# A change to a kernel

A Trainium2 kernel in Tile. Each change is traced through the code before it is run; then its result is given, and at the end why.

## The inputs

From the reference program:

~~~python
kernel_name = 'mk_conv_attn_hybrid_d4_conv_nchw96_8ba86c'
~~~

The reference program's inputs, by name, type and shape:

~~~text
x: float32 [4, 96, 64, 64]
L0_conv_ln_g: float32 [2, 96]
L0_conv_ln_b: float32 [2, 96]
L0_conv_in_w: float32 [2, 96, 384]
L0_conv_conv_w: float32 [2, 192, 4]
L0_conv_conv_b: float32 [2, 192]
L0_conv_xproj_w: float32 [2, 192, 38]
L0_conv_dt_w: float32 [2, 6, 192]
L0_conv_dt_b: float32 [2, 192]
L0_conv_A_log: float32 [2, 192, 16]
L0_conv_Dp: float32 [2, 192]
L0_conv_out_w: float32 [2, 192, 96]
L0_conv_gp_w: float32 [96, 96]
L0_conv_gp_b: float32 [96]
L0_conv_fus_w: float32 [96, 192]
L0_conv_fus_b: float32 [96]
L0_conv_bn_g: float32 [96]
L0_conv_bn_b: float32 [96]
L1_conv_conv_w: float32 [96, 1, 7, 7]
L1_conv_conv_b: float32 [96]
L1_conv_ln_g: float32 [96]
L1_conv_ln_b: float32 [96]
L1_conv_w1: float32 [96, 384]
L1_conv_b1: float32 [384]
L1_conv_w2: float32 [384, 96]
L1_conv_b2: float32 [96]
L1_conv_layer_scale: float32 [96, 1, 1]
L2_attn_Wqkv: float32 [96, 288]
L2_attn_bqkv: float32 [288]
L2_attn_Wff: float32 [96, 96]
L2_attn_bff: float32 [96]
L2_ffn_W1: float32 [384, 96]
L2_ffn_b1: float32 [384]
L2_ffn_W2: float32 [96, 384]
L2_ffn_b2: float32 [96]
L3_attn_w1: float32 [192, 96]
L3_attn_bn1_gamma: float32 [192]
L3_attn_bn1_beta: float32 [192]
L3_attn_bn1_mean: float32 [192]
L3_attn_bn1_var: float32 [192]
L3_attn_r: float32 [192, 192]
L3_attn_i: float32 [192, 192]
L3_attn_rb: float32 [192]
L3_attn_ib: float32 [192]
L3_attn_w2: float32 [96, 192]
L3_attn_bn2_gamma: float32 [96]
L3_attn_bn2_beta: float32 [96]
L3_attn_bn2_mean: float32 [96]
L3_attn_bn2_var: float32 [96]
L3_ffn_W1: float32 [384, 96]
L3_ffn_b1: float32 [384]
L3_ffn_W2: float32 [96, 384]
L3_ffn_b2: float32 [96]
~~~

## The kernel

This version passes the check below. Parts that the changes do not touch are left out, as marked.

~~~python
from contextlib import ExitStack
import numpy as np
import concourse.bass as bass
import concourse.tile as tile
from concourse import mybir
from concourse.masks import make_identity
F32 = mybir.dt.float32
F16 = mybir.dt.float16
F8 = mybir.dt.float8e5
BF16 = mybir.dt.bfloat16
AF = mybir.ActivationFunctionType
ALU = mybir.AluOpType
PSUM = bass.MemoryType.PSUM
DRAM = bass.MemoryType.DRAM
B, C, HW, L = 4, 96, 64, 4096
NT = B * L
T = 1024
NSC = L // T
MB = 512
EPS = 1e-5
DIN, NST, DTR = 192, 16, 6
HID = 384
# ... lines 23 to 26 left out
for _name, _w in (
    [(f"{k}{i}", w) for i in range(2) for k, w in (("ln_g", 1), ("ln_b", 1))]
    + [("gp_b", 1), ("fus_b", 1), ("bn_g", 1), ("bn_b", 1)]
    + [("c_b", 1), ("c_ln_g", 1), ("c_ln_b", 1), ("c_b2", 1), ("c_ls", 1)]
    + [("bff", 1), ("f2_b2", 1), ("f3_b2", 1), ("g2", 1), ("be2", 1), ("m2", 1), ("v2", 1)]
):
    V96[_name] = (_n, _w)
    _n += _w
# ... lines 35 to 41 stand in the diff
class Net:
    def __init__(self, tc, ins, out):
        self.tc, self.nc, self.ins, self.out = tc, tc.nc, ins, out
    def v(self, name, j=0, w=1):
        a = V96[name][0] + j
        return self.vec[:, a : a + w]
    def v128(self, name, j=0, w=1):
        a = V128[name][0] + j
        return self.vec128[:, a : a + w]
    def rsqrt(self, pool, src, name):
        nc = self.nc
        p, n = src.shape
# ... lines 54 to 57 left out
    def consts(self, ctx):
        tc, nc, ins = self.tc, self.nc, self.ins
        pool = ctx.enter_context(tc.tile_pool(name="const", bufs=1))
# ... lines 61 to 69 left out
        self.ident = pool.tile([128, 128], F32, name="ident")
        make_identity(nc, self.ident)
        self.center = pool.tile([C, C], F32, name="center")
        nc.vector.tensor_scalar_add(self.center, self.ident[:C, :C], -1.0 / C)
# ... lines 74 to 76 left out
    def layer0(self, dram, scratch):
        tc, nc, ins = self.tc, self.nc, self.ins
        x_in = ins["x"]
        with ExitStack() as ctx:
# ... lines 81 to 87 stand in the diff
                t = pool.tile(shape, dtype, name=name)
                nc.sync.dma_start(t, ins[name])
                return t
            def small(rows, cols):
                return psum.tile([128, MB], F32, name="w_ps", tag="ps")[:rows, :cols]
            w_x = cp.tile([C + 1, 2, 4, DIN], F32, name="w_x")
# ... lines 94 to 107 stand in the diff
            fbias = cp.tile([C, B], F32, name="fbias")
            pooled = cp.tile([C, B * NSC], F32, name="pooled")
            with tc.tile_pool(name="l0s", bufs=1) as wk:
                in_w = load(wk, "in_w", [C, 2, HID])
                nc.scalar.activation(nega, self.v128("A", 0, 48), AF.Exp)
                nc.vector.tensor_scalar_mul(nega, nega, -1.0)
                row = load(wk, "conv_rows", [1, 2 * 4 * DIN])
                one = wk.tile([1, C + 1], F32, name="one")
                nc.vector.memset(one, 1.0)
                rows = wk.tile([C + 1, 2 * 4 * DIN], F32, name="conv_taps")
                for a in range(0, 2 * 4 * DIN, MB):
                    ps = small(C + 1, MB)
                    nc.tensor.matmul(ps, one, row[:, a : a + MB], start=True, stop=True)
                    nc.scalar.copy(rows[:, a : a + MB], ps)
                rows = rows.rearrange("p (i k d) -> p i k d", i=2, k=4)
                bias = wk.tile([C + 1, 2, DIN], F32, name="conv_bias")
                nc.sync.dma_start(bias[C:], ins["conv_bias"])
                aug = wk.tile([C, C + 1], F32, name="aug")
                for i in range(2):
                    nc.vector.tensor_scalar_mul(aug[:, :C], self.ident[:C, :C], self.v(f"ln_g{i}"))
                    nc.vector.tensor_copy(aug[:, C:], self.v(f"ln_b{i}"))
                    ps = small(C + 1, HID)
                    nc.tensor.matmul(ps, aug, in_w[:, i], start=True, stop=True)
                    for k in range(4):
# ... lines 132 to 146 stand in the diff
            n = cp.tile([C + 1, T + 3], F32, name="n")
            nc.vector.memset(n[C:], 1.0)
            dbl = cp.tile([97 + DTR, T], F32, name="dbl")
            nc.vector.memset(dbl[C:], 1.0)
            r3s = [cp.tile([C, T], BF16, name=f"r3{k}") for k in range(2)]
            for r3 in r3s:
                nc.vector.memset(r3, 0.0)
            xd = dram.tile([C, B, T], F32, name="xd")
            halves = [slice(a, a + MB) for a in range(0, T, MB)]
            AHEAD = 3
            def tile_ps(rows=C):
                return psum.tile([128, MB], F32, name="ps", tag="ps")[:rows]
            def mm(ps, w, rhs, start=True, stop=True, shift=0, **kw):
# ... lines 160 to 190 stand in the diff
                for b in range(B):
                    for s in range(NSC):
                        xt = wk.tile([128, T + 1], F32, name="gp_x", tag="hs", bufs=9)[:C, :T]
                        nc.sync.dma_start(xt, x_in[b, :, s * T : (s + 1) * T])
# ... lines 195 to 197 left out
                pool4 = cp.tile([C, B], F32, name="pool4")
# ... lines 199 to 201 left out
                gp = cp.tile([C, B], F32, name="gp")
# ... lines 203 to 205 left out
                nc.tensor.matmul(ps, fus[:, 1, :], gp, start=True, stop=True)
# ... lines 207 to 212 left out
            def first_stage(k):
                b, s, i = items[k]
                m = made[k]
                steps = {}
                def at_slot(t):
                    def keep(f):
                        steps.setdefault(t - 24, []).append(f)
                    return keep
                @at_slot(-10)
# ... lines 222 to 227 left out
                @at_slot(-6)
                def _():
                    m["ps"] = [tile_ps(), tile_ps()]
                    for at, ps in zip(halves, m["ps"]):
                        nc.tensor.matmul(ps, self.center, m["xn"][:, at], start=True, stop=True)
                @at_slot(-5)
                def _():
                    m["sq"] = wk.tile([C, T], F32, name="sq", tag="sq")
                    for at, ps in zip(halves, m["ps"]):
                        nc.scalar.activation(m["sq"][:, at], ps, AF.Square)
                        nc.scalar.copy(n[:C, 3 + at.start : 3 + at.stop], ps)
                @at_slot(-4)
                def _():
                    m["ps"] = [tile_ps(), tile_ps()]
                    for at, ps in zip(halves, m["ps"]):
                        nc.tensor.matmul(ps, self.ones, m["sq"][:, at], start=True, stop=True)
                @at_slot(-3)
# ... lines 245 to 248 left out
                @at_slot(-2)
                def _():
                    for at, ps in zip(halves, m["ps"]):
                        x = n[:C, 3 + at.start : 3 + at.stop]
# ... lines 253 to 287 stand in the diff
                        nc.scalar.copy(dbl[:nb, at], ps[:nb])
                    cd = m["cd"] = dram.tile([2 * NST, T], F32, name="cd", tag="cd", bufs=2)
                    nc.sync.dma_start(cd, dbl[: 2 * NST])
                def less(r):
                    for at, ps in zip(halves, m["ps"]):
                        nc.tensor.matmul(ps[:C], part[:, r], r3[:, at], start=False, stop=True, skip_group_check=True)
                def next_part(r):
                    rows = slice(32 * r + 32, 32 * r + 64)
# ... lines 296 to 350 stand in the diff
                for s4 in range(4):
                    nc.sync.dma_start(
                        t[32 * s4 : 32 * s4 + 32], made["cd"][row + s4 : row + s4 + 1].to_broadcast([32, T])
# ... lines 354 to 380 stand in the diff
                mm(x, sel_b[:, order[t][1], :], made[k]["r3"])
                u = psum_x.tile([128, T], F32, name="u", tag="xu")
                return x, u
            def exp(m):
                k, t = divmod(m, NTL)
                h, g, j = order[t]
                col = items[k][2] * 24 + column(t)
# ... lines 388 to 391 left out
                made[k]["da", t] = da
                nc.scalar.activation(da, made[k]["dd", h, j], AF.Exp, scale=nega[:, col : col + 1])
            def times_b(m):
                k, t = divmod(m, NTL)
                h, g, j = order[t]
                u = made[k]["u", t] = wk.tile([128, T], F32, name="up", tag="up", bufs=2)
                nc.gpsimd.tensor_mul(u, made[k]["ud", h, j], made[k]["brep", g])
            def scan(m, x, u):
                k, t = divmod(m, NTL)
                b, s, i = items[k]
                h, g, j = order[t]
                if on_pool(m):
                    u = made[k].pop(("u", t))
                else:
                    nc.vector.tensor_mul(u, made[k]["ud", h, j], x)
                hs = made[k]["hs", t] = wk.tile([128, T + 1], F32, name="hs", tag="hs", bufs=9)
                col = column(t)
                st = state[:, b, i, col : col + 1]
                nc.vector.tensor_tensor_scan(hs[:, 1:], made[k].pop(("da", t)), u, 0.0 if s == 0 else st, ALU.mult, ALU.add)
            def times_c(m):
                k, t = divmod(m, NTL)
                hs = made[k]["hs", t]
                nc.gpsimd.tensor_mul(hs[:, :T], hs[:, 1:], made[k]["crep", order[t][1]])
            def keep_state(m):
                k, t = divmod(m, NTL)
                b, s, i = items[k]
# ... lines 418 to 456 stand in the diff
                        nc.scalar.activation(o[:, at], ps, AF.Identity, bias=fbias[:, b : b + 1])
# ... lines 458 to 481 stand in the diff
                    if 1 <= m <= last:
# ... lines 483 to 507 stand in the diff
                            f()
                    if m in (-20, -17, -14, -11, 3, 5):
                        next(gp)
            mv = cp.tile([C, 2], F32, name="mv")
            nc.vector.bn_aggr(mv, self.stats)
            r = self.rsqrt(cp, mv[:, 1:2], "bn_r")
            nc.vector.tensor_mul(self.osc, r, self.v("bn_g"))
            nc.vector.tensor_mul(r, mv[:, 0:1], self.osc)
            nc.vector.tensor_sub(self.osh, self.v("bn_b"), r)
    def consts2(self, wk, small):
        tc, nc, ins = self.tc, self.nc, self.ins
        pool = self.pool2
        def load(name, shape, dtype=F32):
            t = pool.tile(shape, dtype, name=name)
            nc.sync.dma_start(t, ins[name])
            return t
        self.c_w1 = load("c_w1", [C, HID])
        self.c_w2 = load("c_w2", [128, 3, C])
        self.c_b1 = pool.tile([128, 3], F32, name="c_b1s")
        ps = small(128, 4)
# ... lines 528 to 531 left out
        nc.vector.tensor_add(self.c_b1, self.v128("c_b1", 0, 3), ps[:, :3])
# ... lines 533 to 539 left out
        self.wkv = load("wkv", [C + 1, 2 * C])
        self.wqt = load("wqt", [C, C + 1])
        self.wff = load("wff", [C, C])
        self.mask = load("mask", [C, C])
        self.ffn = {}
        for k in ("f2", "f3"):
            a = wk.tile([C, HID], F32, name="w1raw", tag="raww1")
            nc.sync.dma_start(a, ins[f"{k}_w1"])
            w1 = pool.tile([C, HID], F8, name=f"{k}w1q")
            nc.vector.tensor_copy(w1, a, saturate=False)
# ... lines 550 to 555 left out
            for b, src in ((b1, self.v128(f"{k}_b1", 0, 3)), (b2, self.v(f"{k}_b2"))):
                q = wk.tile(list(b.shape), F8, name="bq", tag=f"bq{b.shape[0]}{k}")
                nc.vector.tensor_copy(q, src, saturate=False)
                nc.vector.tensor_copy(b, q)
            self.ffn[k] = (w1, w2, b1, b2)
        self.a_w1 = load("a_w1", [C + 1, NF])
        rows = wk.tile([C + 1, 4, NF], F32, name="bn1_rows")
        nc.sync.dma_start(rows, ins["bn1_rows"].partition_broadcast(C + 1))
        s1 = wk.tile([C + 1, NF], F32, name="bn1_s")
        nc.scalar.activation(s1, rows[:, 3, :], AF.Sqrt, bias=self.eps[: C + 1])
        nc.vector.reciprocal(s1, s1)
        nc.vector.tensor_mul(s1, s1, rows[:, 0, :])
        nc.vector.tensor_mul(self.a_w1[:C], self.a_w1[:C], s1[:C])
        shift = wk.tile([C + 1, NF], F32, name="bn1_b")
        nc.vector.tensor_mul(shift, s1, rows[:, 2, :])
        nc.vector.tensor_sub(self.a_w1[C:], rows[C:, 1, :], shift[C:])
# ... lines 572 to 590 left out
    def layer1(self, scratch, t):
# ... lines 592 to 595 left out
        with ExitStack() as ctx:
# ... lines 597 to 599 left out
            with (
                tc.manual_schedule(engines=engines),
                tc.tile_pool(name="l1a", bufs=1) as wk,
                tc.tile_pool(name="l1ap", bufs=1, space=PSUM) as psum,
            ):
                for at in (slice(0, 2), slice(NR + 2, NR + 4)):
                    nc.gpsimd.memset(xt[:, :, :, at], 0.0)
                def tokens(b, s):
# ... lines 608 to 635 left out
                def load(g):
                    w = wk.tile([128, GC, 4, 128], F32, name="band", tag="band", bufs=3)
                    nc.sync.dma_start(w, ins["band"][g])
                    return w
# ... lines 640 to 669 left out
            psum = ctx.enter_context(tc.tile_pool(name="l1p", bufs=1, space=PSUM))
            acc, sq, xc, g = {}, {}, {}, {}
# ... lines 672 to 678 left out
            def centered(i):
# ... lines 680 to 683 left out
                xc[i] = wk.tile([C, MB], F32, name="xc", tag="xc", bufs=9)
# ... lines 685 to 699 left out
            def out(i):
                ps = psum.tile([C, MB], F32, name="m_ps", tag="m")
                for m in range(3):
                    nc.tensor.matmul(ps, self.c_w2[:, m, :], g[i][:, m, :], start=m == 0, stop=m == 2)
                g.pop(i)
                td = t[:, i * MB : (i + 1) * MB]
                nc.vector.scalar_tensor_tensor(td, ps, self.c_b2, td, ALU.add, ALU.add)
# ... lines 707 to 727 left out
    def norm_steps(self, t, wk, psum):
        nc = self.nc
        xc, sq, rs = {}, {}, {}
        def center(i):
            a = i * MB % NT
            xc[i] = psum.tile([C, MB], F32, name="xc_ps", tag="xc", bufs=3)
# ... lines 734 to 745 left out
    def layer2(self, t, h3):
# ... lines 747 to 750 left out
        with ExitStack() as ctx:
            wk = ctx.enter_context(tc.tile_pool(name="l2w", bufs=1))
            psum = ctx.enter_context(tc.tile_pool(name="l2p", bufs=1, space=PSUM))
# ... lines 754 to 758 left out
            hs = []
# ... lines 760 to 808 left out
            def out(i):
                ps = psum.tile([C, MB], F32, name="o_ps", tag="o")
                nc.tensor.matmul(ps, g[i // NB], block(i), start=True, stop=True)
                td = t[:, i * MB : (i + 1) * MB]
                nc.vector.scalar_tensor_tensor(td, ps, self.v("bff"), td, ALU.add, ALU.add)
# ... lines 814 to 846 left out
    def ffn_steps(self, k, t, wk, psum, tags, out=None):
        nc = self.nc
        w1, w2, b1, b2 = self.ffn[k]
# ... lines 850 to 879 left out
    def qffn(self, t, k, out):
# ... lines 881 to 883 left out
        with ExitStack() as ctx:
            wk = ctx.enter_context(tc.tile_pool(name=f"{k}w", bufs=2))
            psum = ctx.enter_context(tc.tile_pool(name=f"{k}p", bufs=1, space=PSUM))
# ... lines 887 to 901 left out
    def fourier(self, dram, t, h):
# ... lines 903 to 906 left out
        its = [(u, g) for u in range(len(units)) for g in range(0, CG, G)]
        with ExitStack() as ctx:
# ... lines 909 to 930 left out
            def norm(b):
# ... lines 932 to 934 left out
                order = steps[:1]
# ... lines 936 to 938 left out
            def w1(b, n):
# ... lines 940 to 1053 left out
            with tc.manual_schedule(engines=engines):
                for n in range(0, N2, 2):
                    w1(0, n)
                kept = {}
                for j in range(len(its) + 12):
                    main, fill = [], []
                    ub, k = divmod(j - 2 * PER, PER)
                    if j < len(its):
                        main.append(lambda j=j: over_n1(j))
                    blocks = [(ub, n) for n in (8 * k, 8 * k + 4)] if 0 <= ub < len(units) else []
                    if 2 <= j < len(its) + 2:
                        main.append(lambda j=j: fold(j - 2))
                    if blocks:
                        main.append(lambda: over_k1(*blocks[0], kept))
                    if 1 <= j < len(its) + 1:
                        main.append(lambda j=j: over_n2(j - 1))
                    if blocks:
                        main.append(lambda: (w2(*blocks[0], kept), over_k1(*blocks[1], kept)))
                    if 3 <= j < len(its) + 3:
                        main.append(lambda j=j: over_k2(j - 3))
                    if blocks:
                        main.append(lambda: w2(*blocks[1], kept))
                    u, k = divmod(j, PER)
                    if (j - 7) % PER == 0 and 0 <= (j - 7) // PER < len(units):
                        fill.append(lambda j=j: row64((j - 7) // PER))
                    if u + 2 < len(units):
# ... lines 1080 to 1083 left out
                        else:
                            fill += [lambda b=b, n=n: w1(b, n) for n in range(8 * k, 8 * k + 8, 2)]
# ... lines 1086 to 1092 left out
def build(tc, ins, out):
    net = Net(tc, ins, out)
    with ExitStack() as ctx:
        dram = ctx.enter_context(tc.tile_pool(name="dram", bufs=1, space=DRAM))
        scratch = dram.tile([C, NT], F32, name="scratch")
        net.consts(ctx)
        net.layer0(dram, scratch)
        net.pool2 = ctx.enter_context(tc.tile_pool(name="const2", bufs=1))
        tp = ctx.enter_context(tc.tile_pool(name="t", bufs=1))
        t = tp.tile([C, NT], F32, name="t")
        net.layer1(scratch, t)
        with tc.tile_pool(name="h3", bufs=1) as hp:
            h = hp.tile([C + 1, L], F32, name="h")
            net.layer2(t, h)
# ... lines 1107 to 1113 stand in the diff
    sel_b = np.stack([(k[:, None] % 32 == 4 * g + p[None] // 32) for g in range(4)], 1)
    sel_r = (p[:, None] % 32 == p[None, :32]).astype(f32)
    part = np.zeros((C, 2, C))
    for r in range(2):
        for q in range(r + 1, 3):
            part[32 * r : 32 * r + 32, r, 32 * q : 32 * q + 32] = -np.eye(32)
    mask = ((k[:, None] // 16 == k[None] // 16) * 0.25).astype(f32)
    a, k1 = np.arange(N1), np.arange(65)
    th = 2 * np.pi * np.outer(a, k1) / N1
    dft1 = np.concatenate([np.cos(th), -np.sin(th)], 1) / 64
    th = 2 * np.pi * np.outer(np.repeat(np.arange(N2), 4), k1) / L
    tre, tim = np.cos(th), -np.sin(th)
    twid = np.stack([np.concatenate([tre, tre], 1), np.concatenate([tim, -tim], 1)], 1)
    m = np.arange(N2)
    th = 2 * np.pi * np.outer(m, m) / N2
    eye = np.eye(4)
    bc, bs = np.kron(np.cos(th), eye), np.kron(np.sin(th), eye)
    dft2 = np.concatenate([-bs, bc, bs], 1)
    th = np.pi * np.outer(2 * m + 1, m) / N2
    dft64 = np.stack([np.kron(np.cos(th), eye), np.kron(-np.sin(th), eye)], 1)
    k1 = np.arange(64)
    tok = 32 * a[None] + m[:, None]
    th = 2 * np.pi * (k1[:, None, None] * tok[None] % L) / L
    idft = np.concatenate([np.cos(th), -np.sin(th)], 0) / 64
    idft[64] = (1 - 2 * (a % 2)) / 64
    idft[[0, 64]] /= 2
    return {
        "sel_b": sel_b.astype(f32),
        "part": part.astype(f32),
        "sel_r": sel_r,
# ... lines 1144 to 1150 left out
def _bands(w):
    y, x = np.meshgrid(np.arange(2), np.arange(HW), indexing="ij")
    y, x = y.reshape(-1), x.reshape(-1)
    dx = x[:, None] - x[None] + 3
    bands = np.zeros((C, 4, 128, 128), np.float32)
    for k, pairs in enumerate(((-1,), (0,), (1,), (-2, 2))):
        for j in pairs:
            dy = 2 * j + y[:, None] - y[None] + 3
            p, q = np.nonzero((dy >= 0) & (dy < 7) & (dx >= 0) & (dx < 7))
            bands[:, k, p, q] = w[:, dy[p, q], dx[p, q]]
    return bands.reshape(C // 4, 4, 4, 128, 128).transpose(0, 3, 1, 2, 4)
def _lay_out(i):
    f = {k: np.asarray(v) for k, v in i.items()}
    m = {k[8:]: v for k, v in f.items() if k.startswith("L0_conv_")}
    c = {k[8:]: v for k, v in f.items() if k.startswith("L1_conv_")}
    a = {k[8:]: v for k, v in f.items() if k.startswith("L3_attn_")}
# ... lines 1167 to 1170 left out
        v96[k] = m[k]
    v96 |= {"c_b": c["conv_b"], "c_ln_g": c["ln_g"], "c_ln_b": c["ln_b"], "c_b2": c["b2"], "c_ls": c["layer_scale"]}
    v96 |= {"bff": f["L2_attn_bff"], "f2_b2": f["L2_ffn_b2"], "f3_b2": f["L3_ffn_b2"]}
    v96 |= {"g2": a["bn2_gamma"], "be2": a["bn2_beta"], "m2": a["bn2_mean"], "v2": a["bn2_var"]}
# ... lines 1175 to 1181 stand in the diff
        v128[k] = np.tile(v.reshape(48, 4).T, (32, 1))
    vec128 = np.concatenate([v128[k].reshape(128, w) for k, (_, w) in V128.items()], 1)
    xp = m["xproj_w"]
    xp = np.concatenate([xp[..., DTR:]] * 3 + [xp[..., :DTR]], -1)
    fus = m["fus_w"].reshape(C, 2, C)
    wqkv, bqkv = f["L2_attn_Wqkv"], f["L2_attn_bqkv"]
    aug = np.concatenate([wqkv, bqkv[None]], 0)
    arrays = {
        "x": f["x"].reshape(B, C, L),
        "vec96": vec96,
        "vec128": vec128,
        "in_w": m["in_w"].transpose(1, 0, 2),
# ... lines 1194 to 1200 stand in the diff
        "gpw": m["gp_w"].T,
        "band": _bands(c["conv_w"].reshape(C, 7, 7)),
        "c_w1": c["w1"],
        "c_w2": c["w2"].reshape(3, 128, C).transpose(1, 0, 2),
        "ls_row": c["layer_scale"].reshape(1, C),
# ... lines 1206 to 1208 left out
        "bn1_rows": np.stack([a["bn1_gamma"], a["bn1_beta"], a["bn1_mean"], a["bn1_var"]])[None],
        "a_w1": np.concatenate([a["w1"].T, np.zeros((1, NF), np.float32)], 0),
        "a_w2": a["w2"],
    }
    for k in ("f2", "f3"):
        w = f"L{k[1]}_ffn_"
        arrays[f"{k}_w1"] = f[w + "W1"].T
        arrays[f"{k}_w2"] = f[w + "W2"].reshape(C, 3, 128).transpose(2, 1, 0)
    arrays |= _constants()
    return {k: np.ascontiguousarray(v) for k, v in arrays.items()}
def kernel(**inputs):
# ... lines 1220 to 1223 left out
    ins = {
        k: nc.dram_tensor(f"in_{k}", v.shape, mybir.dt.from_np(v.dtype), kind="ExternalInput").ap()
        for k, v in arrays.items()
# ... lines 1227 to 1230 left out
    r = run_bass_kernel_spmd(nc, [{f"in_{k}": v for k, v in arrays.items()}], core_ids=[0])
    return np.asarray(r.results[0]["out"]).reshape(B, C, HW, HW)
~~~

## The check

Each version is built for the chip and then run in the instruction-level simulator with its race detector on. The run must end, and the outputs must be finite and agree with the reference within bounds. A version can fail by a data race, a semaphore race, a deadlock, NaN or inf, wrong values, a read of memory that it has not written, or a refusal by the build. The simulator fills memory that was never written with NaN and refuses most reads of bytes that still belong to an earlier tile. Tile gives a tile its slot at its first write; tiles of one tag take their slots in the order in which the code first writes them, while other ready work may be reordered; a deadlock over slots is found when the kernel is built. The race detector takes semaphore waits and drains, with what follows from them, as order. Queue order serves between TensorE's matmuls and transposes, except in the row-tile case below; on another engine it does not order a compute instruction's write after an earlier compute instruction's read, whatever the distance. It also counts as data races, when nothing orders them, two engines on one PSUM bank and 32-partition quadrant, reads included; two matmuls from different row tiles of one tiling mode into one bank and quadrant; and two Pool instructions in which different Q7 cores both read or both write the same 16 partitions, the cores being counted from each operand's start partition. A wait on an engine's compute instruction covers its earlier compute instructions. Most reads of SBUF or PSUM bytes last written under another tensor's name are refused, padding included.

## Change 1, to the kernel above

~~~diff
--- before.py
+++ after.py
@@ -35,7 +35,7 @@
 NV96 = _n
 V128 = {}
 _n = 0
-for _name, _w in [("A", 48), ("Dp", 4), ("c_b1", 3), ("f2_b1", 3), ("f3_b1", 3), ("id", 48), ("rd", 48), ("rb", 48), ("ib", 48)]:
+for _name, _w in [("A", 48), ("Dp", 6), ("c_b1", 3), ("f2_b1", 3), ("f3_b1", 3), ("id", 48), ("rd", 48), ("rb", 48), ("ib", 48)]:
     V128[_name] = (_n, _w)
     _n += _w
 NV128 = _n
@@ -81,7 +81,7 @@
             cp = ctx.enter_context(tc.tile_pool(name="l0c", bufs=1))
             psum = ctx.enter_context(tc.tile_pool(name="l0p", bufs=2, space=PSUM))
             psum_x = ctx.enter_context(tc.tile_pool(name="l0x", bufs=2, space=PSUM))
-            psum_y = ctx.enter_context(tc.tile_pool(name="l0y", bufs=1, space=PSUM))
+            psum_y = ctx.enter_context(tc.tile_pool(name="l0y", bufs=2, space=PSUM))
             exp_ln = lambda: tc.keep_in_program_order(nc.scalar.preload_act_table_set(ACT_EXP_LN))
             exp_ln()
             def load(pool, name, shape, dtype=F32):
@@ -94,14 +94,14 @@
             w_z = cp.tile([C + 1, 2, DIN], F32, name="w_z")
             sel_b = cp.tile([C, 4, 128], BF16, name="sel_bq")
             part = cp.tile([C, 2, C], BF16, name="partq")
-            fo = cp.tile([128, 2, C], F32, name="fo")
-            dp = cp.tile([128, 2, 2, 128], F32, name="dp")
+            fo = cp.tile([128, 3, C], F32, name="fo")
+            dp = cp.tile([128, 2, 3, 128], F32, name="dp")
             sel_r = load(cp, "sel_r", [128, 32])
-            xproj = load(cp, "xproj", [128, 2, 2, 3 * 2 * NST + DTR])
+            xproj = load(cp, "xproj", [128, 3, 2, 3 * 2 * NST + DTR])
             dtw = cp.tile([97 + DTR, 2, DIN], F32, name="dtw")
             nc.vector.memset(dtw[:C], 0.0)
             nc.sync.dma_start(dtw[C:], ins["dtw"])
-            out_w = load(cp, "out_w", [128, 2, C])
+            out_w = load(cp, "out_w", [128, 3, C])
             fus = load(cp, "fus", [C, 2, C])
             gpw = load(cp, "gpw", [C, C])
             nega = cp.tile([128, 48], F32, name="nega")
@@ -132,15 +132,15 @@
                         nc.vector.tensor_mul(w_x[:, i, k], ps[:, :DIN], rows[:, i, k])
                     nc.vector.tensor_add(w_x[C:, i, 3], w_x[C:, i, 3], bias[C:, i])
                     nc.vector.tensor_copy(w_z[:, i], ps[:, DIN:])
-                    for h in range(2):
-                        nc.vector.tensor_scalar_mul(dp[:, i, h], self.ident, self.v128("Dp", 2 * i + h))
+                    for p in range(3):
+                        nc.vector.tensor_scalar_mul(dp[:, i, p], self.ident, self.v128("Dp", 3 * i + p))
                 nc.vector.tensor_copy(sel_b, load(wk, "sel_b", [C, 4, 128]))
                 nc.vector.tensor_copy(part, load(wk, "part", [C, 2, C]))
-                owt = load(wk, "out_wt", [C, 2 * 128])
-                for h in range(2):
+                owt = load(wk, "out_wt", [C, 3 * 128])
+                for p in range(3):
                     ps = small(128, C)
-                    nc.tensor.matmul(ps, owt[:, 128 * h : 128 * h + 128], fus[:, 0, :], start=True, stop=True)
-                    nc.vector.tensor_copy(fo[:, h, :], ps)
+                    nc.tensor.matmul(ps, owt[:, 128 * p : 128 * p + 128], fus[:, 0, :], start=True, stop=True)
+                    nc.vector.tensor_copy(fo[:, p, :], ps)
             wk = ctx.enter_context(tc.tile_pool(name="l0w", bufs=1))
             halo = cp.tile([C + 1, B, 2, 3], F32, name="halo")
             state = cp.tile([128, B, 2, 24], F32, name="state")
@@ -160,31 +160,24 @@
                 for at in halves:
                     at_in = slice(at.start + shift, at.stop + shift)
                     nc.tensor.matmul(ps[:, at], w, rhs[:, at_in], start=start, stop=stop, **kw)
-            place = [slice(a, a + MB) for a in range(0, T + MB, MB)]
-            parts = [[(slice(0, 128), at, slice(0, 128))] for at in halves]
-            parts.append([(slice(128, DIN), at, slice(64 * q, 64 * q + 64)) for q, at in enumerate(halves)])
-            def spread(w, rhs, shift, h):
-                out = []
-                for unit in parts[2 * h : 2 * h + 2]:
-                    ps = tile_ps(128)
-                    for cols, at, rows in unit:
-                        tokens = rhs[:, at.start + shift : at.stop + shift]
-                        nc.tensor.matmul(ps[rows], w[:, cols], tokens, start=True, stop=True, skip_group_check=True)
-                    out.append(ps)
-                return out
-            def mm_parts(ps, w0, w1, x, at, start=True):
-                q = slice(64 * (at.start // MB), 64 * (at.start // MB) + 64)
-                nc.tensor.matmul(ps, w0, x[:, at], start=start, stop=False)
-                nc.tensor.matmul(ps, w1[q], x[q, T:], start=False, stop=True)
-            def to_dram(x, name):
-                if x.shape[-1] == T:
-                    d = dram.tile([128, T], F32, name=name, tag=name, bufs=2)
-                    nc.sync.dma_start(d, x)
-                else:
-                    d = dram.tile([64, T], F32, name=name, tag=name, bufs=2)
-                    for q, at in enumerate(halves):
-                        nc.sync.dma_start(d[:, at], x[64 * q : 64 * q + 64])
-                return d
+            both = [(at, slice(64 * q, 64 * q + 64)) for q, at in enumerate(halves)]
+            def spread(ws, rhs, p):
+                ps = tile_ps(128)
+                for k, (w, shift) in enumerate(ws):
+                    for at, rows in both:
+                        nc.tensor.matmul(
+                            ps[rows],
+                            w[:, 64 * p : 64 * p + 64],
+                            rhs[:, at.start + shift : at.stop + shift],
+                            start=k == 0,
+                            stop=k == len(ws) - 1,
+                            skip_group_check=True,
+                        )
+                return ps
+            def join(pss, w, x, start=True):
+                for p in range(3):
+                    for ps, (at, rows) in zip(pss, both):
+                        nc.tensor.matmul(ps, w[rows, p], x[rows, p], start=start and p == 0, stop=p == 2)
             def exp_set():
                 nc.scalar.preload_act_table_set(ACT_EXP_LN)
             def global_pool():
@@ -253,35 +246,26 @@
                         nc.vector.tensor_mul(x, x, ps)
                     if s < NSC - 1:
                         nc.gpsimd.tensor_copy(halo[:, b, i], n[:, T:])
-                def conv(unit):
-                    ps = m["xc", unit] = tile_ps(128)
-                    for k in range(4):
-                        for cols, at, rows in parts[unit]:
-                            nc.tensor.matmul(
-                                ps[rows],
-                                w_x[:, i, k, cols],
-                                n[:, at.start + k : at.stop + k],
-                                start=k == 0,
-                                stop=k == 3,
-                                skip_group_check=True,
-                            )
-                for unit in range(3):
-                    at_slot(unit - 1)(lambda unit=unit: conv(unit))
-                    if unit == 0:
-                        at_slot(0)(lambda: m.update(xc=wk.tile([128, T + MB], F32, name="xc", tag="xc", bufs=2)))
-                    at_slot(unit)(lambda unit=unit: nc.scalar.copy(m["xc"][:, place[unit]], m["xc", unit]))
+                def parts_of(name, ws, rhs, slots, bufs):
+                    def into(p, ps):
+                        if p == 0:
+                            m[name] = wk.tile([128, 3, MB], F32, name=name, tag=name, bufs=bufs)
+                        nc.scalar.copy(m[name][:, p], ps)
+                    for p, (t, out) in enumerate(slots):
+                        at_slot(t)(lambda p=p: m.update({(name, p): spread(ws, rhs, p)}))
+                        at_slot(out)(lambda p=p: into(p, m[name, p]))
+                parts_of("xc", [(w_x[:, i, k], k) for k in range(4)], n, ((-1, 0), (0, 1), (2, 3)), 2)
                 @at_slot(3)
                 def _():
                     nc.scalar.activation(m["xc"], m["xc"], AF.Silu)
                     exp_set()
                 nb = 6 * NST + DTR
                 r3 = m["r3"] = r3s[k % 2]
-                @at_slot(6)
+                @at_slot(5)
                 def _():
                     m["ps"] = [tile_ps(128), tile_ps(128)]
-                    for at, ps in zip(halves, m["ps"]):
-                        mm_parts(ps[:nb], xproj[:, 0, i], xproj[:, 1, i], m["xc"], at)
-                @at_slot(7)
+                    join([ps[:nb] for ps in m["ps"]], xproj[:, :, i], m["xc"])
+                @at_slot(6)
                 def _():
                     for at, ps in zip(halves, m["ps"]):
                         nc.scalar.copy(r3[:32, at], ps[:32])
@@ -296,55 +280,42 @@
                     for at, ps in zip(halves, m["ps"]):
                         nc.scalar.copy(r3[rows, at], ps[rows])
                 for r in range(2):
-                    at_slot(8 + 2 * r)(lambda r=r: less(r))
-                    at_slot(9 + 2 * r)(lambda r=r: next_part(r))
-                def dt(h):
-                    m["ps"] = spread(dtw[:, i], dbl, 0, h)
-                def out(name, h):
-                    if h == 0:
-                        m[name] = wk.tile([128, T + MB], F32, name=name, tag=name, bufs=1 if name == "delta" else 2)
-                    for to, ps in zip(place[2 * h : 2 * h + 2], m["ps"]):
-                        nc.scalar.copy(m[name][:, to], ps)
-                at_slot(12)(lambda: dt(0))
-                at_slot(13)(lambda: out("delta", 0))
-                at_slot(13)(lambda: dt(1))
-                at_slot(14)(lambda: out("delta", 1))
-                @at_slot(15)
+                    at_slot(7 + 2 * r)(lambda r=r: less(r))
+                    at_slot(8 + 2 * r)(lambda r=r: next_part(r))
+                parts_of("delta", [(dtw[:, i], 0)], dbl, ((10, 11), (10, 11), (11, 12)), 1)
+                @at_slot(12)
                 def _():
                     nc.scalar.activation(m["delta"], m["delta"], AF.Softplus)
                     exp_set()
-                def z_in(h):
-                    m["ps"] = spread(w_z[:, i], n, 3, h)
-                at_slot(15)(lambda: z_in(0))
-                at_slot(16)(lambda: out("z", 0))
-                at_slot(16)(lambda: z_in(1))
-                at_slot(17)(lambda: out("z", 1))
-                @at_slot(16)
+                parts_of("z", [(w_z[:, i], 3)], n, ((13, 14), (13, 14), (14, 15)), 2)
+                @at_slot(13)
                 def _():
-                    m["dd"], m["ud"] = [], []
-                    for h in range(2):
-                        m["dd"].append(to_dram(m["delta"][:, T * h : T + MB * h], f"dd{h}"))
-                def du(h):
-                    to = slice(T * h, T + MB * h)
-                    u = wk.tile([128, T], F32, name="du", tag="du")[:, : T - MB * h]
-                    nc.gpsimd.tensor_mul(u, m["delta"][:, to], m["xc"][:, to])
-                    m["ud"].append(to_dram(u, f"ud{h}"))
-                at_slot(17)(lambda: du(0))
-                at_slot(21)(lambda: du(1))
+                    m["dd"] = dram.tile([DIN, T], F32, name="dd", tag="dd", bufs=2)
+                    for at, rows in both:
+                        nc.sync.dma_start(m["dd"].rearrange("(p c) t -> c p t", p=3)[:, :, at], m["delta"][rows])
+                def du(p, n):
+                    if p == 0:
+                        m["ud"] = dram.tile([DIN, T], F32, name="ud", tag="ud", bufs=2)
+                    of = slice(p, p + n)
+                    u = wk.tile([128, 2, MB], F32, name="du", tag="du")[:, :n]
+                    nc.gpsimd.tensor_mul(u, m["delta"][:, of], m["xc"][:, of])
+                    to = m["ud"].rearrange("(p c) t -> c p t", p=3)[:, of]
+                    for at, rows in both:
+                        nc.sync.dma_start(to[:, :, at], u[rows])
+                at_slot(14)(lambda: du(0, 1))
+                at_slot(20)(lambda: du(1, 2))
                 @at_slot(19)
                 def _():
                     nc.scalar.activation(m["z"], m["z"], AF.Silu)
                     exp_set()
-                for j in range(4):
-                    at_slot((19, 19, 20, 21)[j])(lambda j=j: load_d(m, "dd", 0, j))
-                    at_slot((19, 20, 22, 23)[j])(lambda j=j: load_d(m, "ud", 0, j))
-                for g, t in ((0, 20), (1, 22), (2, 25), (3, 27)):
+                for p in range(3):
+                    for j in range(2):
+                        at_slot((16, 24, 32)[p] + j)(lambda p=p, j=j: load_d(m, "dd", p, j))
+                        at_slot((18, 26, 34)[p] + j)(lambda p=p, j=j: load_d(m, "ud", p, j))
+                for g, t in ((0, 10), (1, 21), (3, 23), (2, 25)):
                     at_slot(t)(lambda g=g: load_c(m, g))
-                at_slot(18)(lambda: load_b(m, 2))
-                at_slot(22)(lambda: load_b(m, 3))
-                for j in range(2):
-                    at_slot((33, 34)[j])(lambda j=j: load_d(m, "dd", 1, j))
-                    at_slot((34, 36)[j])(lambda j=j: load_d(m, "ud", 1, j))
+                at_slot(12)(lambda: load_b(m, 3))
+                at_slot(15)(lambda: load_b(m, 2))
                 return steps
             def load_s(made, name, row, bufs):
                 t = wk.tile([128, T], F32, name=name, tag=name, bufs=bufs)
@@ -354,27 +325,28 @@
                     )
                 return t
             def load_c(made, g):
-                made["crep", g] = load_s(made, "crep", NST + 4 * g, 4)
+                made["crep", g] = load_s(made, "crep", NST + 4 * g, 5)
             def load_b(made, g):
-                made["brep", g] = load_s(made, f"brep{g}", 4 * g, 1)
-            def load_d(made, k, h, j):
-                t = wk.tile([128, T], F32, name=f"{k}b", tag=f"{k}b", bufs=5)
+                made["brep", g] = load_s(made, f"brep{g}", 4 * g, g - 1)
+            def load_d(made, k, p, j):
+                t = wk.tile([128, T], F32, name=f"{k}b", tag=f"{k}b", bufs=4)
+                row = 64 * p + 32 * j
                 for s4 in range(4):
-                    nc.sync.dma_start(t[32 * s4 : 32 * s4 + 32], made[k][h][32 * j : 32 * j + 32])
-                made[k, h, j] = t
+                    nc.sync.dma_start(t[32 * s4 : 32 * s4 + 32], made[k][row : row + 32])
+                made[k, p, j] = t
             items = [(b, s, i) for s in range(NSC) for i in range(2) for b in range(B)]
             made = [{} for _ in items]
-            order = [(0, g, j) for g in (0, 2, 1, 3) for j in range(4)]
-            order = order[:4] + order[4:6] + order[8:12] + order[12:14] + order[6:8] + order[14:16]
-            order += [(1, g, j) for g in (0, 1) for j in range(2)] + [(1, 3, 0), (1, 2, 0), (1, 2, 1), (1, 3, 1)]
-            pool_tiles = (4, 5, 10, 11, 14, 15, 20, 23)
+            eight = [(0, 0), (0, 1), (3, 0), (1, 1), (1, 0), (3, 1), (2, 0), (2, 1)]
+            order = [(p, g, j) for p in range(3) for g, j in eight]
+            pool_tiles = (2, 5, 7, 10, 13, 15, 18, 21)
+            group_starts = (0, 3, 6, 8, 11, 14, 16, 19, 22)
             NTL = len(order)
             last = len(items) * NTL
             def on_pool(m):
                 return m % NTL in pool_tiles
             def column(t):
                 h, g, j = order[t]
-                return (h * 4 + j) * 4 + g
+                return (h * 2 + j) * 4 + g
             def rep(m):
                 k, t = divmod(m, NTL)
                 x = psum_x.tile([128, T], F32, name="rep", tag="xu")
@@ -418,39 +390,37 @@
                 col = column(t)
                 if s < NSC - 1:
                     nc.scalar.copy(state[:, b, i, col : col + 1], made[k]["hs", t][:, T:])
-            def start_y(k, h):
-                y = made[k]["y"] = psum_y.tile([128, T], F32, name="y", tag="y")[:, : T - MB * h]
-                for at in place[: 2 - h]:
-                    rhs = made[k]["xc"][:, T * h + at.start : T * h + at.stop]
-                    nc.tensor.matmul(y[:, at], dp[:, items[k][2], h], rhs, start=True, stop=True)
-            def sum_y(k, ts, q):
-                for t in ts:
-                    h, g, j = order[t]
-                    nc.tensor.matmul(
-                        made[k]["y"][64 * q + 32 * j : 64 * q + 32 * j + 32] if h else made[k]["y"][32 * j : 32 * j + 32, halves[q]],
-                        sel_r,
-                        made[k]["hs", t][:, halves[q]],
-                        start=False,
-                        stop=True,
-                        skip_group_check=True,
-                    )
-            def gate(k, h):
-                z = made[k]["z"][:, T * h : T + MB * h]
-                nc.vector.tensor_mul(z, made[k]["y"], z)
+            def start_y(k, p):
+                y = made[k]["y", p] = psum_y.tile([128, MB], F32, name="y", tag="y")
+                nc.tensor.matmul(y, dp[:, items[k][2], p], made[k]["xc"][:, p], start=True, stop=True)
+            def sum_y(k, t0):
+                for q, at in enumerate(halves):
+                    for t in (t0, t0 + 1):
+                        p, g, j = order[t]
+                        row = 64 * q + 32 * j
+                        nc.tensor.matmul(
+                            made[k]["y", p][row : row + 32],
+                            sel_r,
+                            made[k]["hs", t][:, at],
+                            start=False,
+                            stop=True,
+                            skip_group_check=True,
+                        )
+            def gate(k, p):
+                z = made[k]["z"][:, p]
+                nc.vector.tensor_mul(z, made[k]["y", p], z)
             def project(k):
                 b, s, i = items[k]
-                x, z = made[k]["x"], made[k]["z"]
-                for at in halves:
-                    ps = made[k]["out", at.start] = tile_ps()
-                    nc.tensor.matmul(ps, fus[:, 0] if i else self.ident[:C, :C], x[:, at], start=True, stop=False)
-                    w = fo if i else out_w
-                    mm_parts(ps, w[:, 0], w[:, 1], z, at, start=False)
+                pss = made[k]["out"] = [tile_ps(), tile_ps()]
+                for at, ps in zip(halves, pss):
+                    w = fus[:, 0] if i else self.ident[:C, :C]
+                    nc.tensor.matmul(ps, w, made[k]["x"][:, at], start=True, stop=False)
+                join(pss, fo if i else out_w, made[k]["z"], start=False)
             def finish(k):
                 b, s, i = items[k]
                 o = wk.tile([C, T], F32, name="o", tag="sq")
                 a = b * L + s * T
-                for at in halves:
-                    ps = made[k]["out", at.start]
+                for at, ps in zip(halves, made[k]["out"]):
                     if i == 0:
                         nc.scalar.copy(o[:, at], ps)
                     else:
@@ -458,24 +428,20 @@
                         nc.vector.bn_stats(self.stats[:, (a + at.start) // MB, :], o[:, at])
                 nc.sync.dma_start(scratch[:, a : a + T] if i else xd[:, b], o)
                 made[k].clear()
-            b_slots = {1: 4, 2: 5, 6: 10, 8: 11, 11: 14, 12: 15, 15: 20, 19: 23}
-            sums = {5: [((0, 1, 2, 3), 0)], 7: [((0, 1, 2, 3), 1)], 9: [((4, 5, 6, 7), 0)], 10: [((4, 5, 6, 7), 1)]}
-            sums |= {13: [((8, 10, 9, 11), 0)], 14: [((8, 10, 9, 11), 1)], 17: [((12, 14, 13, 15), 0)]}
-            sums |= {18: [((12, 14, 13, 15), 1)], 22: [((16, 17), 0), ((16, 17), 1), ((18, 19), 0), ((18, 19), 1)]}
-            sums |= {25: [((20, 23), 0), ((20, 23), 1), ((21, 22), 0), ((21, 22), 1)]}
+            b_slots = {2: 5, 4: 7, 7: 10, 9: 13, 12: 15, 15: 18, 18: 21, 23: NTL + 2}
             engines = {mybir.EngineType.PE, mybir.EngineType.DVE, mybir.EngineType.Activation, mybir.EngineType.Pool}
             with tc.manual_schedule(engines=engines):
                 gp = global_pool()
                 stages = [first_stage(k) for k in range(len(items))]
                 first = min(stages[0])
-                for m in range(first, last + 8):
+                for m in range(first, last + 17):
                     k, t = divmod(m, NTL)
                     if 0 <= m < last:
                         scan(m, *xu)
                     if 0 <= m + 1 < last:
                         if on_pool(m + 1):
                             exp(m + 1)
-                        elif (t + 1) % NTL in (0, 6, 12, 16, 18, 21):
+                        elif (t + 1) % NTL in group_starts:
                             xu = rep(m + 1)
                     if 0 <= m + AHEAD < last and not on_pool(m + AHEAD):
                         exp(m + AHEAD)
@@ -483,25 +449,22 @@
                         times_c(m - 1)
                     if 3 <= m < last + 3:
                         keep_state(m - 3)
-                    if 0 <= m < last and t in b_slots:
+                    if -1 <= m and t in b_slots and m - t + b_slots[t] < last:
                         times_b(m - t + b_slots[t])
                     for k0 in range(max(k - 1, 0), min(k + 1, len(items))):
                         at = m - NTL * k0
-                        if at == 3:
-                            start_y(k0, 0)
-                        if at == 20:
-                            start_y(k0, 1)
-                        for ts, q in sums.get(at, ()):
-                            sum_y(k0, ts, q)
-                        if at == 19:
-                            gate(k0, 0)
-                        if at == 25:
+                        for p in range(3):
+                            if at == 8 * p + 3:
+                                start_y(k0, p)
+                            if at - 8 * p in (4, 6, 8, 10):
+                                sum_y(k0, at - 4)
+                            if at == 8 * p + 11:
+                                gate(k0, p)
+                        if at == 34:
                             made[k0]["x"] = load_x(*items[k0])
-                        if at == 26:
-                            gate(k0, 1)
-                        if at == 28:
+                        if at == 39:
                             project(k0)
-                        if at == 29:
+                        if at == 40:
                             finish(k0)
                     for k0 in range(max(k - 1, 0), min(k + 3, len(items))):
                         for f in stages[k0].get(m - NTL * k0, ()):
@@ -1107,7 +1070,7 @@
             net.fourier(dram, t, h)
         net.qffn(t, "f3", out)
 def _parts(a):
-    return np.stack([a[:128], np.concatenate([a[128:]] * 2)], 1)
+    return np.concatenate([np.moveaxis(a.reshape(3, 64, *a.shape[1:]), 0, 1)] * 2)
 def _constants():
     f32 = np.float32
     p, k = np.arange(128), np.arange(C)
@@ -1175,7 +1138,7 @@
     vec96 = np.concatenate([v96[k].reshape(C, w) for k, (_, w) in V96.items()], 1)
     v128 = {}
     v128["A"] = m["A_log"].reshape(2, 6, 32, 4, 4).transpose(4, 2, 0, 1, 3).reshape(128, 48)
-    v128["Dp"] = _parts(m["Dp"].T).transpose(0, 2, 1).reshape(128, 4)
+    v128["Dp"] = _parts(m["Dp"].T).transpose(0, 2, 1).reshape(128, 6)
     for k, v in (("c_b1", c["b1"]), ("f2_b1", f["L2_ffn_b1"]), ("f3_b1", f["L3_ffn_b1"])):
         v128[k] = v.reshape(3, 128).T
     for k, v in (("rd", np.diagonal(a["r"])), ("id", np.diagonal(a["i"])), ("rb", a["rb"]), ("ib", a["ib"])):
@@ -1194,7 +1157,7 @@
         "xproj": _parts(xp.transpose(1, 0, 2)),
         "dtw": np.concatenate([m["dt_w"].transpose(1, 0, 2), m["dt_b"][None]], 0),
         "out_w": _parts(m["out_w"][0]),
-        "out_wt": np.concatenate([m["out_w"][1].T, m["out_w"][1, 128:].T], 1),
+        "out_wt": _parts(m["out_w"][1]).transpose(2, 1, 0).reshape(C, 3 * 128),
         "conv_rows": m["conv_w"].transpose(0, 2, 1).reshape(1, -1),
         "conv_bias": m["conv_b"].reshape(1, 2, DIN),
         "fus": fus.transpose(2, 1, 0),
~~~

### Trace

1. Hunks in order.
- `V128`: "Dp" grows from 4 to 6 columns.
- `psum_y`: bufs 1 to 2.
- `fo`, `dp`, `xproj`, `out_w`: three parts of 64 channels, with both token halves stacked on 128 partitions.
- Weight preparation: loops over `p` in 3.
- `spread`, `join` replace `spread`, `mm_parts`, `to_dram`.
- `first_stage`: `parts_of` allocates `xc`, `delta`, `z` (tags of those names, bufs 2, 1, 2) and fills them from tag "ps". All slots move. `dd`, `ud` become DRAM tiles [192, T].
- Loads: `crep` bufs 5, `brep3` bufs 2, `brep2` bufs 1, `ddb`/`udb` bufs 4.
- `order`, `pool_tiles`, `group_starts`, `b_slots`: new schedule.
- `start_y`, `sum_y`, `gate`, `project`, `finish`: y in one bank per part; project moves from 28 to 39, finish from 29 to 40.
- Host: `_parts`, "Dp", "out_wt".

2. PSUM space. Tag "ps" is [128, 512] F32, one bank, two buffers: 2 banks. Tag "xu" is [128, 1024], two banks each, two buffers: 4. Tag "y" was one tile of 2 banks and is now two of 1. The total is 8 banks both times, so this fits, with no spare bank for a third "ps".

3. Host layout. For `a` of 192 rows, `a.reshape(3, 64, ...)`, `moveaxis` 0 to 1 gives [64, 3, ...], doubled to [128, 3, ...]. Partition 64q + c, part p is channel 64p + c. `m["Dp"].T` gives [128, 3, 2], transposed to [128, 2, 3], column 3i + p, as `self.v128("Dp", 3 * i + p)` reads. "out_wt" is [96, 3, 128], flattened with column 128p + row, as `owt[:, 128 * p : 128 * p + 128]` reads. "A" is laid out as (2, 6 blocks of 32, 4 g); `(h * 2 + j) * 4 + g` with h up to 2 covers blocks 0 to 5. These agree.

4. Matmul legality in `spread` and `join`. `ps[rows]` starts at partition 0 or 64; `w[rows, p]` and `x[rows, p]` share start partition 0 or 64. In `join` the two row tiles write different tiles of `pss`, thus different banks, so no row-tile conflict within one bank. In `spread` the two halves write different quadrants, so one `start=True` does not clear the other's bits, as the Trainium skill's PSUM page states. Closed.

5. Step numbering. `steps.setdefault(t - 24, [])` and `stages[k0].get(m - NTL * k0)` put slot t of item k at m = 24k + t - 24. The `at` events of item k are at m = 24k + at.

6. Scan-side operands. `order[2]` = (0, 3, 0): `times_b(2)` runs at m = -1 for item 0. `ud` (0, 0) is loaded at slot 18, m = -6, and `brep` 3 at slot 12, m = -12. Part 1 loads at slot 26, m = 2; `times_b(10)` comes at t = 7. Part 2 loads at slot 34, m = 10; `times_b(18)` at t = 15. All pool tiles have g of 2 or 3, the only `brep` tiles loaded. The names exist when read.

7. Slots of `crep`: item k writes g0 at 24k - 14, when four of item k-1 live: five in all. g1 comes at 24k - 3; g0 of k-1 has its last `times_c` (t = 17) at 24k - 6. `ddb`: at 24k - 8 the two of part 0 join part 2 of k-1, four in all; part 1 arrives at 24k, after the last exp of k-1 at 24k - 4. `delta` with one buffer is written at slot 11, after `du` of k-1 at slot 20, which is 15 steps before. These rings turn.

8. Tag "ps" over one period, by m mod 24: 18 takes two (read at 19), 20 takes two (read through 22), 23, 0 and 2 take one each, 5 takes two (held to slot 10 by `next_part(1)`), 10 takes two and 11 one for `delta`, 13 takes two and 14 one for `z`, 15 takes two for `project`. At slot 10, `next_part(1)` was appended before the delta spreads, so its reads come first.

9. `project` against the pending z2 copy at mod 15. The second output tile needs the slot whose reader is `into(2)` at slot 15, later in the code but on ScalarE. Does that block? By itself no: the copy needs only the earlier spread, and ScalarE can run it while TensorE waits.

10. Tag "z", bufs 2, is the other side. `m[name] = wk.tile([128, 3, MB], ..., bufs=bufs)` is first written by `nc.scalar.copy(m[name][:, p], ps)` with p = 0 at slot 14, m = 24k - 10. Item k therefore needs the slot of item k-2. Last reader of that: `join(pss, fo if i else out_w, made[k]["z"], start=False)` in `project(k-2)`, at m = 24(k-2) + 39 = 24k - 9. That is one step after the write that needs the slot. Before the change, z was first written at slot 16 and project stood at 28, m = 24k - 20, well before.

11. Real numbers, k = 2. Items 0 and 1 take the two z slots at m = -10 and 14.
- m = 37 (slot 13 of item 2): `spread` for z parts 0 and 1 takes both "ps" slots.
- m = 38 (slot 14): `into(0)` is the first write of item 2's z. It waits for release of item 0's z. `into(1)` writes that same tile. Then `spread` for part 2 asks for a third "ps".
- m = 39: `if at == 39: project(k0)` with k0 = 0, which is in `range(max(k - 1, 0), ...)` as k = 1. It opens with `[tile_ps(), tile_ps()]`.

12. Can any order break this? `project(0)` must get "ps" slots, and tiles of one tag are first written in code order: z0, z1, z2 of item 2, then the two of project. z2 needs the slot of z0 or z1, released only after their copies `into(0)` and `into(1)`. Those need a z slot, freed only after `project(0)` or, for item 1, `project(1)` at m = 63, later still. So copy waits for project, project waits for "ps", and "ps" waits for copy. The cycle involves two tags with two buffers each and no alternative slot; reordering of other ready work does not touch it.

13. Could z of item 0 be released before? `gate` writes it in place at 11, 19 and 27, and `project` reads `made[k]["z"]` itself, so the tile's release depends on that join. No copy stands between. The cycle holds.

14. Remaining places: `xc` of k is written at 24k - 24, with k-2 last read by `start_y` at 24k - 29, so that ring is free. `y` with two banks: `start_y` of p at 8p + 3, and `gate` of p-2 at 8p - 5, also free. `finish` and `sq` share one buffer, with o written at mod 16 and sq at mod 19; nothing there blocks.

15. Weighing. No operand or shape fault shows in the printed lines, and PSUM fits at exactly 8 banks. The slot cycle between "z" and "ps" at item 2 is present on every schedule, and such a deadlock is found at the build, before any simulated value. The forecast is a deadlock.

Verdict before the run: it deadlocks (chance of passing: 4 in 100).

### Result

The version deadlocked.

~~~text
DeadlockException: Deadlock detected!
Tile w_ps_570 (needed by I-571, InstMatmult from kernel.py::199) is waiting for a slot of tag 'ps' of pool 'l0p' (bufs=2); all of that tag's slots are held by ps_562, ps_563.
Tile ddb_633 (needed by I-634, InstDMACopy from kernel.py::335) is waiting for a slot of tag 'ddb' (without tag= or offset=, a tile's tag is its name) of pool 'l0w' (bufs=4); all of that tag's slots are held by ddb_383, ddb_458, ddb_482, ddb_615.
Tile x_1236 (needed by I-1237, InstDMACopy from kernel.py::204) is waiting for a slot of tag 'x' (without tag= or offset=, a tile's tag is its name) of pool 'l0w' (bufs=2); all of that tag's slots are held by x_1127, x_755.
If the tiles on a line above must be live at the same time, raise bufs= for their tag or give some of them another tag.
  line 1192, in kernel: with tile.TileContext(nc) as tc:
~~~

## Trying a fix

Tile w_ps_570 is first written at line 199, likely the matmul on `fus[:, 1, :]`. It waits for ps_562 and ps_563. The six matmuls of item 1's `join`, now at slot 5, fill 564 to 569, so both belong to m = 5, where `next(gp)` runs after the stages. `manual_schedule` keeps TensorE in program order, so `less` at slots 7 and 9, still using that pair, stands behind the blocked matmul. Moving `join` from slot 6 to 5 set this off. The ddb_633 and x_1236 lines follow from the stall. The pooled step can precede m = 5. The cycle of step 12 is separate and comes later: z is first written at 24k - 10, `project(k - 2)` runs at 24k - 9. Its z spreads must follow `project`, which needs no extra buffer.

~~~diff
--- before.py
+++ after.py
@@ -288,5 +288,5 @@
                     nc.scalar.activation(m["delta"], m["delta"], AF.Softplus)
                     exp_set()
-                parts_of("z", [(w_z[:, i], 3)], n, ((13, 14), (13, 14), (14, 15)), 2)
+                parts_of("z", [(w_z[:, i], 3)], n, ((15, 16), (15, 16), (16, 17)), 2)
                 @at_slot(13)
                 def _():
@@ -470,5 +470,5 @@
                         for f in stages[k0].get(m - NTL * k0, ()):
                             f()
-                    if m in (-20, -17, -14, -11, 3, 5):
+                    if m in (-20, -17, -14, -11, 3, 4):
                         next(gp)
             mv = cp.tile([C, 2], F32, name="mv")
~~~

At m = 4 the xc copies are issued and `join` has not begun, so w_ps finds a slot. `project` then takes both ps tiles at 15 mod 24, `finish` reads them at 16 before `into(0)`, and the last z copy at 17 precedes the centering at 18 and Silu at 19. PSUM and SBUF totals stay as they are. The other printed rings turn. Left-out lines, such as the reader of w_ps, and SBUF space remain the risk. Chance of passing: 83 in 100.

The patched version passed the check.

The run confirms that both edits together build and compute correctly; it tests neither hunk alone, and the patched version was not run on a chip. The patch cures the fault by order alone, with no added wait or buffer, and keeps the whole layout. It gives up two slots of lead for the z spreads, and the last pooled step comes one step earlier. The cause says "likely" of a left-out line, line 199 of the failing version, though `nc.tensor.matmul(ps, fus[:, 1, :], gp, start=True, stop=True)` is printed and counts to that line.

## Why change 1 failed

The rule comes from the code and the message: an instruction on an in-order engine may not wait for a slot whose release needs a later instruction of that engine. Before the change the join pair was taken at slot 6, m = 6 for item 1, after the last `next(gp)`.

The z cycle has the same rule across two engines: the z copy on ScalarE waits for `project`, and `project` stands on TensorE behind a spread that waits for that copy. Before the change `project` stood at 28, ahead of the z writes.

On a chip. The build stops while the instructions are being ordered, so no program exists and nothing reaches a chip.

The trace in hindsight. Right outcome, wrong place. Steps 9 to 13 decided it with the z/"ps" cycle at item 2, m = 38; the build names the pair of item 1, m = 5. Step 8 had the key fact, "5 takes two (held to slot 10 by `next_part(1)`)", but its list of takers of "ps" left out the printed `next(gp)` at m = 5, whose `w_ps` shares the tag.

The z cycle is sound by the code, but the message does not show it and no run isolates it. The patched version lacks it: the first z write is at 24k - 8, after `project(k-2)` at 24k - 9. Step 1's "All slots move" is too wide: the first two `xc` spreads stay at slots -1 and 0, and the Silu calls on `xc` and z stay at slots 3 and 19.

To carry over. When a step that holds every slot of a tag over several schedule slots is moved, list all takers of that tag in the window, one-time setup generators such as `next(gp)` included. Check that none stands on its in-order engine before an instruction of that engine that the release needs, directly or through another engine.
